# A change to a kernel

A Trainium2 kernel in raw Bass. Each change is traced through the code before it is run; then its result is given, and at the end why.

## The inputs

From the reference program:

~~~python
kernel_name = 'mk_vit_tower_d1_tok_img768_r4_4915f4'
~~~

The reference program's inputs, by name, type and shape:

~~~text
x: float32 [4, 3, 64, 64]
L0_tok_W0: float32 [64, 48]
L0_tok_b0: float32 [64]
L0_tok_W1: float32 [64, 192]
L0_tok_b1: float32 [64]
L0_tok_W2: float32 [64, 768]
L0_tok_b2: float32 [64]
L0_tok_Wf: float32 [192, 192]
L0_tok_bf: float32 [192]
L0_tok_idx0: int32 [4096]
L0_tok_idx1: int32 [1024]
L0_tok_idx2: int32 [256]
L0_attn_W_qkv: float32 [2304, 192]
L0_attn_W_out: float32 [192, 768]
L0_ffn_Wr: float32 [192, 8]
L0_ffn_w1: float32 [8, 192, 768]
L0_ffn_w3: float32 [8, 192, 768]
L0_ffn_w2: float32 [8, 768, 192]
L0_ffn_s1: float32 [192, 768]
L0_ffn_s3: float32 [192, 768]
L0_ffn_s2: float32 [768, 192]
~~~

## The kernel

This version passes the check below. Parts that the changes do not touch are left out, as marked.

~~~python
from contextlib import ExitStack
import numpy as np
import concourse.bass as bass
from concourse import mybir
ALU = mybir.AluOpType
ACT = mybir.ActivationFunctionType
AX = mybir.AxisListType
F32 = mybir.dt.float32
F32R = mybir.dt.float32r
I32 = mybir.dt.int32
P = 128
B = 4
CH = 3
GP = 16
EMB = 64
N1, C1 = 1024, 12
N2, C2 = 256, 48
X12 = 8 * B * C1 + 2 * B * C2
TOK = 256
N = B * TOK
NT = N // P
D = 192
KC = 2
TAIL = D - P
DW = P + 2 * TAIL
PLANES = 3
HEADS = 12
DH = 64
INNER = HEADS * DH
PAIRS = HEADS // 2
AHEAD = PAIRS // 2
LOGIT_GAIN = 8.0
EXPERTS = 8
FF = 768
FM = FF // P
CAP = 320
CT = (P, P, CAP - 2 * P)
SLOTS = EXPERTS * CAP
DROPPED = 8192.0
SHARED_CHUNK = 512
EW = 32 + EXPERTS
RSQRT_START = float(0x5F3759DF)
RW = DW + 2
INIT_ROWS = 5
TRASH = N
LN_EPS = 1e-5
W13 = 2 * FF
def vit_tower(nc, ins, out):
    with ExitStack() as ctx:
        def sem(name):
            return ctx.enter_context(nc.semaphore(name))
        def sb(name, shape, dt=F32, where=ctx):
            return where.enter_context(nc.sbuf_tensor(name, shape, dt))
        slots_in = nc.dram_tensor("slots_in", [SLOTS, RW], F32, kind="Internal").ap()
        bank = ctx.enter_context(nc.psum_tensor("bank", [P, 8, 512], F32))
# ... lines 56 to 77 left out
        mv2 = sb("mv2", [P, NT, 2])
        early = ExitStack()
        wq = sb("wq", [P, PLANES, 3 * INNER], F32R, early)
        wo = sb("wo", [P, PAIRS, D], F32, early)
        negmax = sb("negmax", [P, 3, 2], F32, early)
        rowsum = sb("rowsum", [P, 3, 2], F32, early)
        rinv = sb("rinv", [P, 3, 2], F32, early)
        tok = ExitStack()
        idx0 = sb("idx0_s", [P, 2 * GP], I32, tok)
# ... lines 87 to 102 left out
        bcat = sb("bcat", [P, 2], F32, tok)
        wft = sb("wft", [P, 2, D], F32, tok)
        x0t = sb("x0t", [GP * CH, 2, B, P], F32, tok)
        x1t = sb("x1t", [96, 2, B, 64], F32, tok)
        x2t = sb("x2t", [96, 8, B, 16], F32, tok)
        o1s = sb("o1s", [P, 2, EMB], F32, tok)
        o2s = sb("o2s", [EMB, EMB], F32, tok)
        cat_a = sb("cat_a", [P, 2, B, P], F32, tok)
        cat_b = sb("cat_b", [EMB + 1, 2, B, P], F32, tok)
        tok.close()
        xn = sb("xn", [P, 2, DW], F32, early)
        xt_hi = sb("xt_hi", [P, KC, TOK], F32R, early)
        xt_lo = sb("xt_lo", [P, KC, TOK], F32R, early)
        qs = sb("qs", [P, AHEAD, 2, TOK], F32R, early)
        ks = sb("ks", [P, AHEAD, 2, TOK], F32R, early)
        v = sb("v", [P, 2, INNER], F32, early)
        prob = sb("prob", [P, 3, 2, TOK], F32, early)
        prob_t = sb("prob_t", [P, 2, 2, TOK], F32, early)
        ot = sb("ot", [P, PAIRS, TOK], F32, early)
        early.close()
        late = ctx.enter_context(ExitStack())
        xs = sb("xs", [P, 2, NT, RW], F32, late)
        x2_hi = sb("x2_hi", [P, KC, N], F32R, late)
        hs = sb("hs", [P, FM, N], F32, late)
        gate = sb("gate", [P, 2, 512], F32, late)
        rk = sb("rk", [P, 2, NT, 4], F32, late)
        slot = sb("slot", [P, 2, NT], I32, late)
        base = sb("base", [P, 2, NT], F32, late)
        oh = sb("oh", [P, 2, NT, EW], F32, late)
        score = sb("score", [P, NT, EW], F32, late)
        big = [sb(f"rt{i}", [P, NT, EXPERTS], F32, late) for i in range(5)]
        sml = [sb(f"rs{i}", [P, NT], F32, late) for i in range(8)]
        ranking = ExitStack()
        oh_t = sb("oh_t", [P, 2, N], F32R, ranking)
        sc_t = sb("sc_t", [P, N], F32R, ranking)
        cmp = sb("cmp", [P, 2, N + P], F32, ranking)
        ranking.close()
        he = sb("he", [P, FM, CAP], F32, late)
        xd = sb("xd", [P, 2, 3, RW], F32, late)
        wn = sb("wn", [P, 2, 3, 2], F32, late)
        xd_hi = sb("xd_hi", [P, KC, CAP], F32R, late)
        xd_lo = sb("xd_lo", [P, KC, CAP], F32R, late)
        ye = sb("ye", [P, 2, 3, D], F32, late)
        consts_in = sem("consts_in")
        idx_in = sem("idx_in")
        wqkv_in = sem("wqkv_in")
        wo_in = sem("wo_in")
        wr_in = sem("wr_in")
        w2s_in = sem("w2s_in")
        idx12_in, x12_in = sem("idx12_in"), sem("x12_in")
        g0_in = [sem("g0_in_half0"), sem("g0_in_half1")]
        first_raw_in = [sem("first_raw_in_0"), sem("first_raw_in_1")]
        raw_in = [sem("raw_in_0"), sem("raw_in_1")]
        first_w2e_in = sem("first_w2e_in")
        w2e_in = [sem("w2e_in_0"), sem("w2e_in_1")]
        xd_in = [sem("xd_in_0"), sem("xd_in_1")]
        empty_ready = sem("empty_ready")
        slots_empty = sem("slots_empty")
        scattered = sem("scattered")
        out_base = sem("out_base")
        trash_zeroed = sem("trash_zeroed")
        added = [sem("added_0"), sem("added_1")]
        x12_split = sem("x12_split")
        picks = sem("picks")
        picked = sem("picked")
        picked_copied = sem("picked_copied")
# ... lines 169 to 177 left out
        xn_ready = sem("xn_ready")
        xt_done = sem("xt_done")
        xt_hi_ready = sem("xt_hi_ready")
        xt_lo_ready = sem("xt_lo_ready")
        proj_done = sem("proj_done")
        q_hi_ready = sem("q_hi_ready")
        k_hi_ready = sem("k_hi_ready")
        q_ready = sem("q_ready")
        k_ready = sem("k_ready")
        vproj_done = sem("vproj_done")
        v_ready = sem("v_ready")
        scores_done = [sem("scores_done_even"), sem("scores_done_odd")]
        max_ready = sem("max_ready")
        exp_done = sem("exp_done")
        norm_done = sem("norm_done")
        pt_done = sem("pt_done")
        pt_ready = sem("pt_ready")
        pv_done = sem("pv_done")
        o_ready = sem("o_ready")
        oproj_done = sem("oproj_done")
        resid_done = sem("resid_done")
        pool_hi = sem("pool_hi")
        pool_lo = sem("pool_lo")
        reg_waited = sem("reg_waited")
        raw_split = sem("raw_split")
        xn2_ready = sem("xn2_ready")
        xs1_ready = sem("xs1_ready")
        x2t_done = sem("x2t_done")
        x2_hi_ready = sem("x2_hi_ready")
        x2_lo_ready = sem("x2_lo_ready")
        wr_split = sem("wr_split")
        logits_done = sem("logits_done")
        lsh_ready = sem("lsh_ready")
        ex_ready = sem("ex_ready")
        topk_ready = sem("topk_ready")
        late_zeroed = sem("late_zeroed")
        sct_done = sem("sct_done")
# ... lines 215 to 230 left out
        STEPS = ["t2", "o2", "i2_0", "i2_1", "t1", "o1", "t0_0", "a_0", "t0_1a", "a_1a", "t0_1b", "a_1b"]
        STEP = {s: i + 1 for i, s in enumerate(STEPS)}
        FUSED_AT = (((2, 0), (2, 1), (3, 0), (3, 1)), ((6, 0), (1, 0), (3, 0), (3, 1)))
        NPRE = 6
        X2_BANK = (6, 7, 6, 1)
        MSTEPS = [(c, m) for c in range(N // SHARED_CHUNK) for m in range(FM)]
        GROUPS = [(k, g) for k in range(2) for g in range(NT // 4)]
        block = ctx.enter_context(nc.Block())
        @block.sync
        def _(sp):
# ... lines 241 to 250 left out
            sp.dma_start(raw_qkv, ins["wqkv"]).then_inc(wqkv_in, 16)
            sp.dma_start(wo[:], ins["wo"]).then_inc(wo_in, 16)
            sp.wait_ge(scattered, 16 * 2 * NT)
            def load_slots(e, par):
                full = slots_in[bass.ds(e * CAP, 2 * P), :].rearrange("(t p) d -> p t d", p=P)
                sp.dma_start(xd[:, par, 0:2, :], full).then_inc(xd_in[par], 16)
                sp.dma_start(xd[0:CT[2], par, 2, :], slots_in[bass.ds(e * CAP + 2 * P, CT[2]), :]).then_inc(xd_in[par], 16)
            def load_up(e, par):
                sp.wait_ge(raw_split, e + 2)
                sp.dma_start(raw[:, 1 - par], ins["w13"][bass.ds(e + 2, 1)].rearrange("o p c -> (o p) c")).then_inc(raw_in[1 - par], 16)
            def load_down(e, par):
                sp.wait_ge(ye_done, 3 * e + 3)
                sp.dma_start(w2e[:, par], ins["w2"][bass.ds(e + 2, 1)].rearrange("o p m d -> (o p) m d")).then_inc(w2e_in[par], 16)
# ... lines 264 to 284 left out
        def _(pool):
# ... lines 286 to 292 left out
            def split(n, dst):
                src = raw[:, n % 2]
                pool.wait_ge(first_raw_in[n % 2], 16 if n < 2 else 16 * (1 + 2 * KC))
                nc.gpsimd.tensor_scalar(dst[:, 0:2].rearrange("p c n -> p (c n)"), src, 1.0, 0.0, ALU.mult, ALU.add).then_inc(pool_hi, 1)
                pool.wait_ge(pool_hi, n + 1)
                nc.gpsimd.tensor_tensor(dst[:, 2], src[:, 0:W13], dst[:, 0].bitcast(F32), ALU.subtract).then_inc(pool_lo, 1)
                pool.wait_ge(pool_lo, n + 1)
                nc.gpsimd.tensor_tensor(dst[TAIL:P, 1], src[TAIL:P, W13:2 * W13], dst[TAIL:P, 1].bitcast(F32), ALU.subtract).then_inc(raw_split, 1)
                pool.wait_ge(raw_split, n + 1)
            pool.wait_ge(g0_in[0], 16 * GP)
# ... lines 303 to 335 left out
            def add_rows(e, par, before=None):
                if before is not None:
                    pool.wait_ge(added[1 - par], before)
                for s, rows in enumerate(CT):
                    pool.wait_ge(ye_copied, 3 * e + s + 1)
                    pool.sem_inc(reg_waited, 1)
                    nc.gpsimd.indirect_dma_start(out=out, out_offset=bass.IndirectOffsetOnAxis(ap=wn[0:rows, par, s, 1:2].bitcast(I32), axis=0),
                                                 in_=ye[0:rows, par, s, :], in_offset=None,
                                                 compute_op=ALU.add).then_inc(added[par], 16)
            def next_hi(e, par, landed):
                pool.wait_ge(raw_in[1 - par], 16 * landed)
                pool.wait_ge(gu_done, len(MSTEPS) + FM * e + FM)
                pool.sem_inc(reg_waited, 1)
                nc.gpsimd.tensor_scalar(we[:, par, 0:2].rearrange("p c n -> p (c n)"), raw[:, 1 - par], 1.0, 0.0, ALU.mult, ALU.add).then_inc(pool_hi, 1)
# ... lines 350 to 364 left out
        def _(pe):
            mm = nc.tensor.matmul
            def product(dst, w, x_hi, x_lo):
                mm(dst, w[:, 2], x_hi[:, 0], start=True, stop=False)
                mm(dst, w[:, 0], x_lo[:, 0], start=False, stop=False)
                mm(dst, w[:, 1], x_lo[:, 1], start=False, stop=False)
                mm(dst, w[:, 1], x_hi[:, 1], start=False, stop=False)
                return mm(dst, w[:, 0], x_hi[:, 0], start=False, stop=True)
            def product_by_token(dst, x_hi, x_lo, w):
                mm(dst, x_hi[:, 0], w[:, 2], start=True, stop=False)
                mm(dst, x_lo[:, 0], w[:, 0], start=False, stop=False)
                mm(dst, x_lo[:, 1], w[:, 1], start=False, stop=False)
                mm(dst, x_hi[:, 1], w[:, 1], start=False, stop=False)
                return mm(dst, x_hi[:, 0], w[:, 0], start=False, stop=True)
# ... lines 379 to 403 left out
            for half in range(2):
                mm(bank[0:EMB, 6 + half, :], o2s[:], i2m[:, half], start=True, stop=True).then_inc(pe_tok, 1)
            pe.wait_ge(picks, 2)
            for half in range(2):
# ... lines 408 to 431 left out
            def turn_half(half, first, end):
                for b in range(first, end):
                    t = nc.tensor.transpose(bank[0:GP * CH, half, b * P:(b + 1) * P], s0[:, half, b], ident[:])
                t.then_inc(pe_tok, 1)
            def level_0(half, first, end, turned_half):
                pe.wait_ge(tok_copied, STEP[turned_half])
                mm(bank[0:EMB, 4 + half, first * P:end * P], w0t[:], x0t[:, half, first:end].rearrange("p b t -> p (b t)"),
                   start=True, stop=True).then_inc(pe_tok, 1)
            def fuse(half, images):
                for b in images:
                    bk, place = FUSED_AT[half][b]
                    dst = bank[:, bk, place * D:(place + 1) * D]
                    mm(dst, cat_a[:, half, b], wft[:, 0], start=True, stop=False)
                    t = mm(dst, cat_b[:, half, b], wft[0:EMB + 1, 1], start=False, stop=True)
                t.then_inc(fused, 1)
# ... lines 447 to 459 left out
            def turn_x(b):
                pe.wait_ge(xn_ready, b + 1)
                for c in range(KC):
                    for half in range(2):
                        t = nc.tensor.transpose(bank[:, 6, c * TOK + half * P:c * TOK + (half + 1) * P],
                                                xn[:, half, c * P:(c + 1) * P], ident[:])
                t.then_inc(xt_done, 1)
            def project(col):
                product(bank[:, 4, 0:TOK], wq[:, :, col:col + P], xt_hi, xt_lo).then_inc(proj_done, 1)
            def project_q(b, p, first=False):
                if not first:
                    pe.wait_ge(k_ready, PAIRS * b + p)
                if p == 0:
                    pe.wait_ge(xt_lo_ready, b + 1)
                project(p * P)
            def project_k(b, p):
                pe.wait_ge(q_ready, PAIRS * b + p + 1)
                project(INNER + p * P)
            def project_v(side, sh, bk):
                cols = slice(2 * INNER + side * (INNER // 2), 2 * INNER + (side + 1) * (INNER // 2))
                rows = slice(sh * P, (sh + 1) * P)
                product_by_token(bank[:, bk, 0:INNER // 2], xt_hi[:, :, rows], xt_lo[:, :, rows], wq[:, :, cols]).then_inc(vproj_done, 1)
            def scores(b, p, first=False):
                at = p % AHEAD
                pe.wait_ge(q_ready, PAIRS * b + p + 1)
                pe.wait_ge(k_ready, PAIRS * b + p + 1)
                if not first:
                    pe.wait_ge(exp_done, HEADS * b + 2 * p - 1)
                for half in range(2):
                    cols = slice(half * P, (half + 1) * P)
                    for i, (q_part, k_part) in enumerate(((1, 0), (0, 1), (0, 0))):
                        for side in range(2):
                            rows = slice(side * DH, (side + 1) * DH)
                            t = mm(bank[:, (2 * p + side) % 3, half * TOK:(half + 1) * TOK], qs[rows, at, q_part, cols], ks[rows, at, k_part],
                                   start=(i == 0), stop=(i == 2))
                            if half == 1 and i == 2:
                                t.then_inc(scores_done[side], 1)
            def turn_probs(b, hd):
                u = HEADS * b + hd
                pe.wait_ge(norm_done, u + 1)
                if hd:
                    pe.wait_ge(pt_ready, u)
                for sh in range(2):
                    for half in range(2):
                        t = nc.tensor.transpose(bank[:, 3, sh * TOK + half * P:sh * TOK + (half + 1) * P],
                                                prob[:, hd % 3, half, sh * P:(sh + 1) * P], ident[:])
                t.then_inc(pt_done, 1)
            def values(b, hd):
# ... lines 508 to 513 left out
                if hd % 2 == 0 and hd:
                    pe.wait_ge(o_ready, PAIRS * b + hd // 2)
                rows = slice(hd % 2 * DH, (hd % 2 + 1) * DH)
                for sh in range(2):
                    t = mm(bank[rows, 5, 0:TOK], v[:, sh, hd * DH:(hd + 1) * DH], prob_t[:, hd % 2, sh],
                           start=(sh == 0), stop=(sh == 1))
                t.then_inc(pv_done, 1)
            def project_out(b, half, bk):
                pe.wait_ge(o_ready, PAIRS * b + PAIRS)
                project_out_part(half, bk, range(PAIRS)).then_inc(oproj_done, 1)
            turn_x(0)
            pe.wait_ge(tok_copied, STEP["a_1b"])
            fuse(1, (1,))
            pe.wait_ge(wq_split, 2)
            project_q(0, 0, first=True)
            project_v(0, 0, 7)
            project_k(0, 0)
            pe.wait_ge(xt_lo_ready, 1)
            project_v(0, 1, 6)
            project_q(0, 1)
            pe.wait_ge(h_in, 3)
            fuse(1, (2, 3))
            project_k(0, 1)
            scores(0, 0, first=True)
            project_q(0, 2)
            pe.wait_ge(h_in, 5)
            pe.wait_ge(wo_in, 16)
            project_k(0, 2)
            scores(0, 1)
            turn_probs(0, 0)
            def image(b, last, first=False):
                for hd in range(HEADS):
                    if hd and hd % 2 == 0 and hd < HEADS - 2:
                        scores(b, hd // 2 + 1)
                    elif hd == HEADS - 2 and not last:
                        scores(b + 1, 0)
                    if hd < 2 * AHEAD:
                        (project_k if hd % 2 else project_q)(b, AHEAD + hd // 2)
                    elif hd > 2 * AHEAD and not last:
                        (project_q if hd % 2 else project_k)(b + 1, (hd - 2 * AHEAD - 1) // 2)
                    elif hd > HEADS - 4 and last:
                        turn_x2(hd - (HEADS - 3))
                    if hd == 2 * AHEAD - 1 and not last:
                        pe.wait_ge(v_ready, 4 * b + 4)
                        turn_x(b + 1)
                    if hd:
                        turn_probs(b, hd)
                    if hd == 3:
                        pe.wait_ge(v_ready, 4 * b + 1)
                        project_v(1, 0, 7)
                    if hd == 4:
                        pe.wait_ge(v_ready, 4 * b + 2)
                        project_v(1, 1, 6)
                    if hd > 0:
                        values(b, hd - 1)
                    if hd < 2 and not first:
                        pe.wait_ge(v_ready, 4 * b + 1 + hd)
                        project_out(b - 1, hd, 7 - hd)
                    if hd == 9 and not last:
                        project_v(0, 0, 7)
                    if hd == 10 and not last:
                        project_v(0, 1, 6)
                if not last:
                    project_k(b + 1, AHEAD - 1)
                    scores(b + 1, 1)
                    values(b, HEADS - 1)
                    turn_probs(b + 1, 0)
                else:
                    pe.wait_ge(o_ready, PAIRS * B - 1)
                    project_out_part(0, 4, range(PAIRS - 1))
                    values(b, HEADS - 1)
                    pe.wait_ge(x2_lo_ready, 2)
                    project_out_part(1, 7, range(PAIRS - 1))
                    pe.wait_ge(o_ready, PAIRS * B)
                    project_out_part(0, 4, (PAIRS - 1,)).then_inc(oproj_done, 1)
                    project_out_part(1, 7, (PAIRS - 1,)).then_inc(oproj_done, 1)
            def project_out_part(half, bk, pairs):
                for p in pairs:
                    t = mm(bank[:, bk, 0:D], ot[:, p, half * P:(half + 1) * P], wo[:, p], start=(p == 0), stop=(p == PAIRS - 1))
                return t
            def turn_x2(q):
                pe.wait_ge(xn2_ready, 2 * q + 2)
                if q == 0:
                    pe.wait_ge(v_ready, 4 * B)
                if q == 2:
                    pe.wait_ge(x2_lo_ready, 1)
                for c in range(KC):
                    for i in range(2):
                        t = nc.tensor.transpose(bank[:, X2_BANK[q], c * TOK + i * P:c * TOK + (i + 1) * P],
                                                xs[:, 0, 2 * q + i, c * P:(c + 1) * P], ident[:])
                t.then_inc(x2t_done, 1)
            image(0, False, first=True)
            with pe.Fori(1, B - 1) as b:
                image(b, False)
            image(B - 1, True)
            def logits(tiles):
                for t in tiles:
                    rows = slice(t * P, (t + 1) * P)
                    x = product_by_token(bank[:, 0, t * EXPERTS:(t + 1) * EXPERTS], x2_hi[:, :, rows], x2_lo[:, :, rows], wr)
                return x
            def hidden(n, weights, m, x_hi, x_lo, cols, w):
                pair = 4 + 2 * (m % 2)
                if not (isinstance(n, int) and n < 2):
                    pe.wait_ge(hid_ready, n - 1)
                for half in range(2):
                    at = half * FF + m * P
                    t = product(bank[:, pair + half, 0:w], weights[:, :, at:at + P], x_hi[:, :, cols], x_lo[:, :, cols])
                t.then_inc(gu_done, 1)
            def shared_hidden(n):
                c, m = MSTEPS[n]
                hidden(n, ws, m, x2_hi, x2_lo, slice(c * SHARED_CHUNK, (c + 1) * SHARED_CHUNK), SHARED_CHUNK)
            pe.wait_ge(raw_split, 1)
            pe.wait_ge(wr_split, 2)
# ... lines 627 to 646 left out
            x.then_inc(sct_done, 1)
            def shared_out(t, bk):
                for m in range(FM):
                    x = mm(bank[:, bk, 0:D], hs[:, m, t * P:(t + 1) * P], w2s[:, m], start=(m == 0), stop=(m == FM - 1))
                x.then_inc(ys_done, 1)
            n = NPRE
            pe.wait_ge(late_zeroed, 4)
            pe.wait_ge(w2s_in, 16)
            for i in range(2 * NT):
# ... lines 656 to 661 left out
                for half in range(2):
                    x = mm(bank[:, b0 + half, :], oh_t[:, k, t * P:(t + 1) * P], sc_t[:, half * 512:(half + 1) * 512],
                           start=True, stop=True)
                x.then_inc(rank_rows, 1)
# ... lines 666 to 680 left out
            def turn_slots(e, par, first=False):
                if first:
                    pe.wait_ge(ys_read, NT)
                else:
                    pe.wait_ge(xd_lo_ready, e)
                pe.wait_ge(xd_in[par], 32 * (e // 2 + 1) if isinstance(e, int) else 32 * (e_pair[0] + 1))
                for c in range(KC):
                    for s, rows in enumerate(CT):
                        t = nc.tensor.transpose(bank[:, c, s * P:s * P + rows], xd[0:rows, par, s, c * P:(c + 1) * P],
                                                ident[0:rows, 0:rows])
                t.then_inc(xdt_done, 1)
# ... lines 692 to 726 left out
        def _(sc):
            fn = nc.scalar.activation
            def copied(step, *ops):
                sc.wait_ge(pe_tok, STEP[step])
                for x in ops:
                    last = x()
                last.then_inc(tok_copied, 1)
            def grouped_rows(dst, src, g):
                return fn(dst.rearrange("p b (g c) -> p g b c", g=g), src.rearrange("p (g b c) -> p g b c", g=g, b=dst.shape[1]), ACT.Copy)
            sc.wait_ge(picked, 1)
            fn(x2p[:].rearrange("p q n -> p (q n)"), bank[0:2 * C2, 6, :], ACT.Copy).then_inc(picked_copied, 1)
            sc.wait_ge(turned, 1)
            for q in range(2):
                x = grouped_rows(s2g[:, 2 * q:2 * q + 2], bank[:, 7, q * 4 * C2:(q + 1) * 4 * C2], 2)
            x.then_inc(grouped, 1)
            copied("t2", lambda: fn(x2t[:].rearrange("p g b t -> p b g t"), bank[0:96, 0, :].rearrange("p (b g t) -> p b g t", b=B, g=8), ACT.Copy))
            copied("o2", lambda: fn(o2s[:], bank[0:EMB, 2, 0:EMB], ACT.Copy))
            sc.wait_ge(consts_in, 16 * 12)
            for half in range(2):
                copied(f"i2_{half}", lambda: fn(cat_b[0:EMB, half].rearrange("p b t -> p (b t)"), bank[0:EMB, 6 + half, :],
                                                ACT.Identity, bias=bcat[0:EMB, 1:2]))
            for half in range(2):
                sc.wait_ge(picked, 2 + half)
                fn(x1p[:, half * 512:(half + 1) * 512], bank[0:B * C1, 4 + half, :], ACT.Copy).then_inc(picked_copied, 1)
            sc.wait_ge(turned, 2)
            grouped_rows(s1g[:], bank[:, 0, 0:8 * B * C1], 8).then_inc(grouped, 1)
            copied("t1", lambda: fn(x1t[:].rearrange("p c b t -> p b c t"), bank[0:96, 1, :].rearrange("p (b c t) -> p b c t", b=B, c=2), ACT.Copy))
            copied("o1", lambda: fn(o1s[:].rearrange("p q e -> p (q e)"), bank[:, 3, 0:2 * EMB], ACT.Copy))
            def copy_half(step, half, first, end):
                copied(step, lambda: fn(x0t[:, half, first:end].rearrange("p b t -> p (b t)"), bank[0:GP * CH, half, first * P:end * P], ACT.Copy))
            def copy_level_0(step, half, first, end):
                copied(step, lambda: fn(cat_a[:, half, first:end].rearrange("p b t -> p (b t)"), bank[:, 4 + half, first * P:end * P],
                                        ACT.Identity, bias=bcat[:, 0:1]))
            def copy_h(n, half, b, images):
                bk, place = FUSED_AT[half][b]
                sc.wait_ge(fused, n)
                fn(h[:].rearrange("p (b i) d -> p i b d", i=2)[:, half, b:b + images],
                   bank[:, bk, place * D:(place + images) * D].rearrange("p (b d) -> p b d", b=images), ACT.Copy).then_inc(h_in, 1)
            copy_half("t0_0", 0, 0, B)
            copy_level_0("a_0", 0, 0, B)
# ... lines 767 to 773 left out
            def copy_x(b):
                sc.wait_ge(xt_done, b + 1)
                fn(xt_hi[:].rearrange("p c t -> p (c t)"), bank[:, 6, :], ACT.Copy).then_inc(xt_hi_ready, 1)
            def hi_part(b, p, n, dst, scale, done):
                sc.wait_ge(proj_done, HEADS * b + n)
                if not (isinstance(b, int) and b == 0 and p < AHEAD):
                    for side in range(2):
                        sc.wait_ge(scores_done[side], PAIRS * b + p - AHEAD + 1)
                fn(dst, bank[:, 4, 0:TOK], ACT.Copy, scale=scale).then_inc(done, 1)
            def copy_q(b, p):
                hi_part(b, p, 2 * p + 1, qs[:, p % AHEAD, 0], LOGIT_GAIN, q_hi_ready)
            def copy_k(b, p):
                hi_part(b, p, 2 * p + 2, ks[:, p % AHEAD, 0], 1.0, k_hi_ready)
            def copy_v(n, side, sh, bk):
                sc.wait_ge(vproj_done, n)
                fn(v[:, sh, side * (INNER // 2):(side + 1) * (INNER // 2)], bank[:, bk, 0:INNER // 2], ACT.Copy).then_inc(v_ready, 1)
            def exps(b, hd):
                sc.wait_ge(max_ready, HEADS * b + hd + 1)
                at = hd % 3
                for half in range(2):
                    last = fn(prob[:, at, half], bank[:, at, half * TOK:(half + 1) * TOK], ACT.Exp,
                              bias=negmax[:, at, half:half + 1], accum_out=rowsum[:, at, half:half + 1])
                last.then_inc(exp_done, 1)
            def copy_probs(b, hd):
                u = HEADS * b + hd
                sc.wait_ge(pt_done, u + 1)
                if hd >= 2:
                    sc.wait_ge(pv_done, u - 1)
                fn(prob_t[:, hd % 2].rearrange("p s t -> p (s t)"), bank[:, 3, :], ACT.Copy).then_inc(pt_ready, 1)
            def copy_o(b, p):
                sc.wait_ge(pv_done, HEADS * b + 2 * p + 2)
                fn(ot[:, p], bank[:, 5, 0:TOK], ACT.Copy).then_inc(o_ready, 1)
            copy_x(0)
            copy_h(4, 1, 1, 1)
            copy_q(0, 0)
            copy_v(1, 0, 0, 7)
            copy_k(0, 0)
            copy_v(2, 0, 1, 6)
            copy_q(0, 1)
            copy_h(5, 1, 2, 2)
            copy_k(0, 1)
            exps(0, 0)
            copy_q(0, 2)
            exps(0, 1)
            copy_k(0, 2)
            exps(0, 2)
            copy_probs(0, 0)
            def image(b, last):
                for hd in range(HEADS):
                    if hd < 2 * AHEAD:
                        (copy_k if hd % 2 else copy_q)(b, AHEAD + hd // 2)
                    elif hd > 2 * AHEAD and not last:
                        (copy_q if hd % 2 else copy_k)(b + 1, (hd - 2 * AHEAD - 1) // 2)
                    if 0 < hd < HEADS - 2:
                        exps(b, hd + 2)
                    elif hd and not last:
                        exps(b + 1, hd + 2 - HEADS)
                    if hd > HEADS - 4 and last:
                        copy_x2(hd - (HEADS - 3))
                    if hd == 2 * AHEAD - 1 and not last:
                        sc.wait_ge(proj_done, HEADS * (b + 1))
                        copy_x(b + 1)
                    if hd:
                        copy_probs(b, hd)
                    if hd == 3:
                        copy_v(4 * b + 3, 1, 0, 7)
                    if hd == 4:
                        copy_v(4 * b + 4, 1, 1, 6)
                    if hd >= 2 and hd % 2 == 0:
                        copy_o(b, hd // 2 - 1)
                    if hd == 9 and not last:
                        sc.wait_ge(pv_done, HEADS * b + HEADS // 2)
                        copy_v(4 * b + 5, 0, 0, 7)
                    if hd == 10 and not last:
                        copy_v(4 * b + 6, 0, 1, 6)
                if not last:
                    copy_k(b + 1, AHEAD - 1)
                copy_o(b, PAIRS - 1)
                if not last:
                    exps(b + 1, 2)
                    copy_probs(b + 1, 0)
            def copy_x2(q):
                sc.wait_ge(x2t_done, q + 1)
                fn(x2_hi[:, :, q * TOK:(q + 1) * TOK], bank[:, X2_BANK[q], :].rearrange("p (c t) -> p c t", c=KC), ACT.Copy).then_inc(x2_hi_ready, 1)
            with sc.Fori(0, B - 1) as b:
                image(b, False)
            image(B - 1, True)
            def silu(n, m, w):
                sc.wait_ge(gu_done, n + 1)
                if not (isinstance(n, int) and n < 2):
                    sc.wait_ge(hid_ready, n - 1)
                fn(gate[:, m % 2, 0:w], bank[:, 4 + 2 * (m % 2), 0:w], ACT.Silu).then_inc(gate_ready, 1)
            for n in range(NPRE):
                silu(n, MSTEPS[n][1], SHARED_CHUNK)
                if n == 1:
                    copy_x2(3)
                    sc.wait_ge(xn2_ready, NT)
                    fn(xs[:, 1, :, 0:DW], xs[:, 0, :, 0:DW], ACT.Copy).then_inc(xs1_ready, 1)
                if n == 2:
                    sc.wait_ge(lsh_ready, 1)
                    fn(big[1][:], big[0][:], ACT.Exp).then_inc(ex_ready, 1)
            sc.wait_ge(late_zeroed, 4)
            sc.wait_ge(sct_done, 1)
            fn(sc_t[0:EW], bank[0:EW, 0:2, :].rearrange("p a c -> p (a c)"), ACT.Copy).then_inc(sct_copied, 1)
            sc.wait_ge(sct_done, 2)
            fn(oh_t[0:EW, 0], bank[0:EW, 2:4, :].rearrange("p a c -> p (a c)"), ACT.Copy).then_inc(sct_copied, 1)
            sc.wait_ge(sct_done, 3)
            fn(oh_t[0:EW, 1], bank[0:EW, 0:2, :].rearrange("p a c -> p (a c)"), ACT.Copy).then_inc(sct_copied, 1)
            for n in range(NPRE, len(MSTEPS)):
                silu(n, MSTEPS[n][1], SHARED_CHUNK)
            def split_slots(e):
                sc.wait_ge(xdt_done, e + 1)
                fn(xd_hi[:], bank[:, 0:KC, 0:CAP], ACT.Copy).then_inc(xd_hi_ready, 1)
            def copy_out(e, par, stored=None):
                if stored is not None:
                    sc.wait_ge(added[par], stored)
                for s, rows in enumerate(CT):
                    sc.wait_ge(ye_done, 3 * e + s + 1)
                    fn(ye[0:rows, par, s], bank[0:rows, 2 + (3 * par + s) % 2, 0:D], ACT.Copy,
                       scale=wn[0:rows, par, s, 0:1]).then_inc(ye_copied, 1)
            def expert(e, par, last, stored=None):
                for m in range(FM):
                    silu(len(MSTEPS) + FM * e + m, m, CAP)
                if not last:
                    split_slots(e + 1)
                copy_out(e, par, stored)
# ... lines 900 to 908 left out
        def _(vec):
# ... lines 910 to 913 left out
            def step(x):
                x.then_inc(dve, 1)
                steps[0] += 1
                vec.wait_ge(dve, offset[0] + steps[0])
            vec.wait_ge(x12_in, 16)
            nc.vector.tensor_copy(x12_hi[:], x12[:]).then_inc(x12_split, 1)
            vec.wait_ge(x12_split, 1)
            tt(x12_lo[:], x12[:], x12_hi[:].bitcast(F32), ALU.subtract).then_inc(x12_split, 1)
            vec.wait_ge(idx12_in, 32)
            for k in range(2):
# ... lines 924 to 929 left out
            def split_lo(src, dst, cols, signal):
                tt(dst[:, 2, cols], src[:, 0, cols], dst[:, 0, cols].bitcast(F32), ALU.subtract)
                tt(dst[TAIL:P, 1, cols], src[TAIL:P, 1, cols], dst[TAIL:P, 1, cols].bitcast(F32), ALU.subtract).then_inc(signal, 1)
            vec.wait_ge(wr_in, 16)
            nc.vector.tensor_copy(wr[:, 0:KC], wr_raw[:]).then_inc(wr_split, 1)
            vec.wait_ge(wr_split, 1)
            split_lo(wr_raw, wr, slice(0, EXPERTS), wr_split)
            vec.wait_ge(empty_ready, 1)
            vec.wait_ge(consts_in, 16 * 12)
# ... lines 939 to 942 left out
            vec.wait_ge(wq_split, 1)
            split_lo(raw_qkv, wq, slice(0, 3 * INNER), wq_split)
            def regroup(half):
                vec.wait_ge(g0_in[half], 16 * GP)
                nc.vector.tensor_copy(s0[:, half].rearrange("p b (g c) -> p b g c", g=GP),
                                      g0[:, half].rearrange("p g (b c) -> p b g c", b=B)).then_inc(grouped_0, 1)
            def inv_std(m, a, n):
                cols = slice(a, a + n)
                var, y, t, half_v = ve[:, cols], rstd[:, cols], nt1[:, cols], hv[:, cols]
                newton = [lambda: tt(t, y, y, ALU.mult), lambda: tt(t, t, half_v, ALU.mult), lambda: stt(y, t, 1.5, y, ALU.add, ALU.mult)]
                return [lambda: ts(var, m[:, cols, 1], LN_EPS, None, ALU.add),
                        lambda: ts(y.bitcast(I32), var.bitcast(I32), 1, None, ALU.arith_shift_right),
                        lambda: ts(y.bitcast(I32), y.bitcast(I32), -1.0, RSQRT_START, ALU.mult, ALU.add),
                        lambda: ts(half_v, var, -0.5, None, ALU.mult)] + 3 * newton
            def moments_of(t):
                return [lambda: nc.vector.bn_stats(stats[:, t], h[:, t]),
                        lambda: nc.vector.bn_aggr(mv[:, t], stats[:, t])]
            def aggregate(t):
                return lambda: nc.vector.bn_aggr(mv2[:, t], stats2[:, t])
            def settle():
                vec.wait_ge(dve, offset[0] + steps[0])
            def tick(n=1):
                for _ in range(n):
                    if chain:
                        settle()
                        chain.pop(0)().then_inc(dve, 1)
                        steps[0] += 1
            def run(fs):
                for f in fs:
                    step(f())
# ... lines 973 to 978 left out
            def normalize(b):
                for half in range(2):
                    t = 2 * b + half
                    m = mv[:, bass.ds(t, 1), 0]
                    r = rstd[:, bass.ds(t, 1)]
                    for to, cols in ((slice(0, D), slice(0, D)), (slice(D, DW), slice(P, D))):
                        x = ts(xn[:, half, to], h[:, bass.ds(t, 1), cols].rearrange("p o d -> p (o d)"), m, r, ALU.subtract, ALU.mult)
                x.then_inc(xn_ready, 1)
            def rest_x(b):
                vec.wait_ge(xt_hi_ready, b + 1)
                tt(xt_lo[:].rearrange("p c t -> p (c t)"), bank[:, 6, :], xt_hi[:].rearrange("p c t -> p (c t)").bitcast(F32),
                   ALU.subtract).then_inc(xt_lo_ready, 1)
            def rest_q(b, p):
                at = p % AHEAD
                vec.wait_ge(q_hi_ready, PAIRS * b + p + 1)
                stt(qs[:, at, 1], bank[:, 4, 0:TOK], LOGIT_GAIN, qs[:, at, 0].bitcast(F32), ALU.mult, ALU.subtract).then_inc(q_ready, 1)
            def rest_k(b, p):
                at = p % AHEAD
                vec.wait_ge(k_hi_ready, PAIRS * b + p + 1)
                tt(ks[:, at, 1], bank[:, 4, 0:TOK], ks[:, at, 0].bitcast(F32), ALU.subtract).then_inc(k_ready, 1)
            def head_max(b, hd):
                vec.wait_ge(scores_done[hd % 2], PAIRS * b + hd // 2 + 1)
                nc.vector.tensor_reduce(negmax[:, hd % 3], bank[:, hd % 3, :].rearrange("p (h s) -> p h s", h=2), AX.X, ALU.max,
                                        negate=True).then_inc(max_ready, 1)
            def head_norm(b, hd):
                vec.wait_ge(exp_done, HEADS * b + hd + 1)
                at = hd % 3
                step(nc.vector.reciprocal(rinv[:, at], rowsum[:, at]))
                for half in range(2):
                    x = ts(prob[:, at, half], prob[:, at, half], rinv[:, at, half:half + 1], None, ALU.mult)
                x.then_inc(norm_done, 1)
            normalize(0)
            rest_x(0)
            rest_q(0, 0)
            rest_k(0, 0)
            rest_q(0, 1)
            rest_k(0, 1)
            head_max(0, 0)
            rest_q(0, 2)
            head_max(0, 1)
            head_norm(0, 0)
            rest_k(0, 2)
            head_max(0, 2)
            head_norm(0, 1)
            def add_heads(b, half, bk):
                vec.wait_ge(oproj_done, 2 * b + half + 1)
                ht = h[:, bass.ds(2 * b + half, 1)].rearrange("p o d -> p (o d)")
                st = stats2[:, bass.ds(2 * b + half, 1)].rearrange("p o d -> p (o d)")
                tt(ht, bank[:, bk, 0:D], ht, ALU.add).then_inc(resid_done, 1)
                vec.wait_ge(resid_done, 2 * b + half + 1)
                step(nc.vector.bn_stats(st, ht))
            def image(b, last, first=False):
                if first:
                    vec.wait_ge(h_in, 5)
                    for t in (2, 3):
                        chain.extend(moments_of(t))
                    chain.extend(inv_std(mv, 2, 2))
                    others = [f for t in range(4, NT) for f in moments_of(t)] + inv_std(mv, 4, NT - 4)
                for hd in range(HEADS):
                    if 0 < hd < HEADS - 2:
                        head_max(b, hd + 2)
                    elif hd and not last:
                        head_max(b + 1, hd + 2 - HEADS)
                    tick(2)
                    if 0 < hd < HEADS - 1:
                        head_norm(b, hd + 1)
                    elif hd and not last:
                        head_norm(b + 1, 0)
                    tick(1)
                    if hd < 2 * AHEAD:
                        (rest_k if hd % 2 else rest_q)(b, AHEAD + hd // 2)
                    elif hd > 2 * AHEAD and not last:
                        (rest_q if hd % 2 else rest_k)(b + 1, (hd - 2 * AHEAD - 1) // 2)
                    tick(3 if hd < 3 else last)
                    if hd in (1, 2) and not first:
                        add_heads(b - 1, hd - 1, 8 - hd)
                    if hd == 2 and last:
                        chain.extend(aggregate(t) for t in range(NT - 2))
                        chain.extend(inv_std(mv2, 0, NT - 2))
                    if hd == 3 and not last:
                        if first:
                            assert not chain
                            settle()
                            chain.extend(others)
                        vec.wait_ge(xt_done, b + 1)
                        normalize(b + 1)
                    if hd == 2 * AHEAD - 1 and not last:
                        rest_x(b + 1)
                    if hd == 8 and last:
                        assert not chain
                        settle()
                        vec.wait_ge(proj_done, HEADS * B)
                    if HEADS - 4 <= hd < HEADS - 1 and last:
                        for t in range(2):
                            normalize_2(2 * (hd - (HEADS - 4)) + t)
                    if hd > HEADS - 4 and last:
                        rest_x2(hd - (HEADS - 3))
                if first:
                    assert not chain
                    settle()
                if not last:
                    rest_k(b + 1, AHEAD - 1)
                    head_max(b + 1, 2)
                    head_norm(b + 1, 1)
                else:
                    add_heads(b, 0, 4)
                    add_heads(b, 1, 7)
            def normalize_2(t):
                ts(xs[:, 0, t, 0:D], h[:, t], mv2[:, t, 0:1], rstd[:, t:t + 1], ALU.subtract, ALU.mult)
                ts(xs[:, 0, t, D:DW], h[:, t, P:D], mv2[:, t, 0:1], rstd[:, t:t + 1], ALU.subtract, ALU.mult).then_inc(xn2_ready, 1)
            def rest_x2(q):
                vec.wait_ge(x2_hi_ready, q + 1)
                cols = slice(q * TOK, (q + 1) * TOK)
                tt(x2_lo[:, :, cols], bank[:, X2_BANK[q], :].rearrange("p (c t) -> p c t", c=KC), x2_hi[:, :, cols].bitcast(F32),
                   ALU.subtract).then_inc(x2_lo_ready, 1)
            image(0, False, first=True)
            before = steps[0]
            per_image = HEADS + 2
            with vec.Fori(1, B - 1) as b:
                offset[0] = per_image * (b - 1)
                image(b, False)
            assert steps[0] - before == per_image
            offset[0] = per_image * (B - 3)
            image(B - 1, True)
# ... lines 1103 to 1107 left out
            def wide(x):
                return x.unsqueeze(2).to_broadcast([P, NT, EXPERTS])
            def mul_hidden(n, m, dst, w):
                vec.wait_ge(gate_ready, n + 1)
                tt(dst, gate[:, m % 2, 0:w], bank[:, 5 + 2 * (m % 2), 0:w], ALU.mult).then_inc(hid_ready, 1)
            done = [0]
            def shared_mul():
                n = done[0]
                if n < len(MSTEPS):
                    c, m = MSTEPS[n]
                    mul_hidden(n, m, hs[:, m, c * SHARED_CHUNK:(c + 1) * SHARED_CHUNK], SHARED_CHUNK)
                    done[0] += 1
# ... lines 1120 to 1131 left out
            step(nc.vector.tensor_reduce(m1, lg, AX.X, ALU.max))
            tt(ls, lg, wide(m1), ALU.subtract).then_inc(lsh_ready, 1)
            vec.wait_ge(ex_ready, 1)
            ex = big[1][:]
            step(nc.vector.tensor_reduce(s1, ex, AX.X, ALU.add))
            step(nc.vector.reciprocal(r1, s1))
            step(tt(pr, ex, wide(r1), ALU.mult))
            def choose(k, vals, top, idx):
                step(nc.vector.tensor_reduce(top, vals, AX.X, ALU.max))
                step(tt(key, vals, wide(top), ALU.is_lt))
                step(stt(key, key, float(EXPERTS), iota8[:], ALU.mult, ALU.add))
                step(nc.vector.tensor_reduce(idx, key, AX.X, ALU.min))
                tt(oh[:, k, :, 32:EW], iota8[:], wide(idx), ALU.is_equal)
                step(tt(chosen[k], iota8[:], wide(idx), ALU.is_equal))
            vec.wait_ge(late_zeroed, 2)
            choose(0, pr, p1, i1)
# ... lines 1148 to 1150 left out
            shared_mul()
            step(tt(tmp, p1, p2, ALU.add))
            step(ts(tmp, tmp, 1e-9, None, ALU.max))
            step(nc.vector.reciprocal(r1, tmp))
            step(tt(xs[:, 0, :, DW], p1, r1, ALU.mult))
            step(tt(xs[:, 1, :, DW], p2, r1, ALU.mult))
            step(tt(ls, chosen[0], wide(xs[:, 0, :, DW]), ALU.mult))
            step(tt(key, chosen[1], wide(xs[:, 1, :, DW]), ALU.mult))
            step(tt(ls, ls, key, ALU.add))
            step(tt(tmp8, chosen[0], chosen[1], ALU.add))
            stt(score[:, :, 32:EW], tmp8, -1.0, ls, ALU.add, ALU.add)
# ... lines 1162 to 1167 left out
            tt(sc_t[32:EW], bank[32:EW, 0:2, :].rearrange("p a c -> p (a c)"), sc_t[32:EW].bitcast(F32),
               ALU.subtract).then_inc(sc_lo_ready, 1)
            def add_shared(t, bk):
                vec.wait_ge(ys_done, t + 1)
                tt(h[:, t], bank[:, bk, 0:D], h[:, t], ALU.add).then_inc(ys_read, 1)
            n_group = 0
            for i in range(2 * NT):
# ... lines 1175 to 1192 left out
                if t % 4 == 3:
# ... lines 1194 to 1198 left out
                    step(tt(s, s, r, ALU.add))
                    tt(slot[:, k, g], s, base[:, k, g], ALU.add).then_inc(slot_ready, 1)
                    n_group += 1
                    vec.wait_ge(slot_ready, n_group)
# ... lines 1203 to 1205 left out
            def rest_slots(e, par, added_before=None):
                vec.wait_ge(xd_hi_ready, e + 1)
                if added_before is not None:
                    vec.wait_ge(added[par], added_before)
                nc.vector.tensor_copy(wn[:, par, 0:2], xd[:, par, 0:2, DW:RW])
                nc.vector.tensor_copy(wn[0:CT[2], par, 2], xd[0:CT[2], par, 2, DW:RW])
                tt(xd_lo[:], bank[:, 0:KC, 0:CAP], xd_hi[:].bitcast(F32), ALU.subtract).then_inc(xd_lo_ready, 1)
            def next_lo(e, par, m):
                w = W13 // (FM // 2)
                cols = slice(m // 2 * w, (m // 2 + 1) * w)
                src, dst = raw[:, par].rearrange("p (c n) -> p c n", c=KC), we[:, 1 - par]
                if m == 0:
                    vec.wait_ge(pool_hi, e + 3)
                if m % 2 == 0:
                    tt(dst[:, 2, cols], src[:, 0, cols], dst[:, 0, cols].bitcast(F32), ALU.subtract)
                else:
                    x = tt(dst[TAIL:P, 1, cols], src[TAIL:P, 1, cols], dst[TAIL:P, 1, cols].bitcast(F32), ALU.subtract)
                    if m == FM - 1:
                        x.then_inc(raw_split, 1)
            def expert(e, par, added_before=None, splits=True):
                if not (isinstance(e, int) and e == 0):
                    vec.wait_ge(ye_done, 3 * e)
                for m in range(FM):
                    mul_hidden(len(MSTEPS) + FM * e + m, m, he[:, m], CAP)
                    if splits:
                        next_lo(e, par, m)
                if not (isinstance(e, int) and e == EXPERTS - 1):
                    rest_slots(e + 1, 1 - par, added_before)
# ... lines 1234 to 1241 left out
def _interp(n_in, n_out):
    pos = (np.arange(n_out, dtype=np.float32) + np.float32(0.5)) * np.float32(n_in / n_out) - np.float32(0.5)
    pos = np.clip(pos, 0.0, n_in - 1).astype(np.float32)
    i0 = np.floor(pos).astype(np.int64)
    i1 = np.minimum(i0 + 1, n_in - 1)
    w = (pos - i0).astype(np.float32)
    m = np.zeros((n_in, n_out), np.float32)
    m[i0, np.arange(n_out)] += np.float32(1.0) - w
    m[i1, np.arange(n_out)] += w
    return m
def _layout(x, W0, b0, W1, b1, W2, b2, Wf, bf, idx0, idx1, idx2, Wqkv, Wout, Wr, w1, w3, w2, s1, s3, s2):
    def patches(p):
        n = 64 // p
        return x.reshape(B, CH, n, p, n, p).transpose(2, 4, 0, 3, 5, 1).reshape(n * n, B * p * p * CH)
# ... lines 1256 to 1282 left out
    rows = np.arange(P * INIT_ROWS).reshape(P, INIT_ROWS)
# ... lines 1284 to 1288 left out
    def chunks(w):
        tail = np.concatenate([w[..., P:, :], w[..., P:, :]], -2)
        return np.stack([w[..., 0:P, :], tail], -2)
# ... lines 1292 to 1299 left out
def kernel(x, L0_tok_W0, L0_tok_b0, L0_tok_W1, L0_tok_b1, L0_tok_W2, L0_tok_b2, L0_tok_Wf, L0_tok_bf,
# ... lines 1301 to 1309 left out
    ins = {k: nc.dram_tensor(f"in_{k}", a.shape, mybir.dt.from_np(a.dtype), kind="ExternalInput").ap() for k, a in arrays.items()}
    out = nc.dram_tensor("out_tokens", (N + CAP, D), F32, kind="ExternalOutput").ap()
# ... lines 1312 to 1315 left out
~~~

## The check

Each version is built for the chip and then run in the instruction-level simulator with its race detector on. The run must end, and the outputs must be finite and agree with the reference within bounds. A version can fail by a data race, a semaphore race, a deadlock, NaN or inf, wrong values, a read of memory that it has not written, or a refusal by the build. The simulator fills memory that was never written with NaN and refuses most reads of bytes that still belong to an earlier tile. The race detector takes semaphore waits and drains, with what follows from them, as order. Queue order serves between TensorE's matmuls and transposes, except in the row-tile case below; on another engine it does not order a compute instruction's write after an earlier compute instruction's read, whatever the distance. It also counts as data races, when nothing orders them, two engines on one PSUM bank and 32-partition quadrant, reads included; two matmuls from different row tiles of one tiling mode into one bank and quadrant; and two Pool instructions in which different Q7 cores both read or both write the same 16 partitions, the cores being counted from each operand's start partition. A wait on an engine's compute instruction covers its earlier compute instructions. Most reads of SBUF or PSUM bytes last written under another tensor's name are refused, padding included.

## Change 1, to the kernel above

~~~diff
--- before.py
+++ after.py
@@ -118,7 +118,8 @@
         v = sb("v", [P, 2, INNER], F32, early)
         prob = sb("prob", [P, 3, 2, TOK], F32, early)
         prob_t = sb("prob_t", [P, 2, 2, TOK], F32, early)
-        ot = sb("ot", [P, PAIRS, TOK], F32, early)
+        ot = sb("ot", [P, 2, PAIRS, TOK], F32R, early)
+        wos = sb("wos", [P, 2, PAIRS, D], F32R, early)
         early.close()
         late = ctx.enter_context(ExitStack())
         xs = sb("xs", [P, 2, NT, RW], F32, late)
@@ -147,6 +148,8 @@
         idx_in = sem("idx_in")
         wqkv_in = sem("wqkv_in")
         wo_in = sem("wo_in")
+        wo_hi_ready = sem("wo_hi_ready")
+        wo_split = sem("wo_split")
         wr_in = sem("wr_in")
         w2s_in = sem("w2s_in")
         idx12_in, x12_in = sem("idx12_in"), sem("x12_in")
@@ -193,6 +196,7 @@
         pt_done = sem("pt_done")
         pt_ready = sem("pt_ready")
         pv_done = sem("pv_done")
+        o_hi_ready = sem("o_hi_ready")
         o_ready = sem("o_ready")
         oproj_done = sem("oproj_done")
         resid_done = sem("resid_done")
@@ -537,7 +541,6 @@
             scores(0, 0, first=True)
             project_q(0, 2)
             pe.wait_ge(h_in, 5)
-            pe.wait_ge(wo_in, 16)
             project_k(0, 2)
             scores(0, 1)
             turn_probs(0, 0)
@@ -589,7 +592,10 @@
                     project_out_part(1, 7, (PAIRS - 1,)).then_inc(oproj_done, 1)
             def project_out_part(half, bk, pairs):
                 for p in pairs:
-                    t = mm(bank[:, bk, 0:D], ot[:, p, half * P:(half + 1) * P], wo[:, p], start=(p == 0), stop=(p == PAIRS - 1))
+                    rows = slice(half * P, (half + 1) * P)
+                    for i, (o_part, w_part) in enumerate(((0, 1), (1, 0), (0, 0))):
+                        t = mm(bank[:, bk, 0:D], ot[:, o_part, p, rows], wos[:, w_part, p],
+                               start=(p == 0 and i == 0), stop=(p == PAIRS - 1 and i == 2))
                 return t
             def turn_x2(q):
                 pe.wait_ge(xn2_ready, 2 * q + 2)
@@ -602,6 +608,7 @@
                         t = nc.tensor.transpose(bank[:, X2_BANK[q], c * TOK + i * P:c * TOK + (i + 1) * P],
                                                 xs[:, 0, 2 * q + i, c * P:(c + 1) * P], ident[:])
                 t.then_inc(x2t_done, 1)
+            pe.wait_ge(wo_split, 1)
             image(0, False, first=True)
             with pe.Fori(1, B - 1) as b:
                 image(b, False)
@@ -802,7 +809,7 @@
                 fn(prob_t[:, hd % 2].rearrange("p s t -> p (s t)"), bank[:, 3, :], ACT.Copy).then_inc(pt_ready, 1)
             def copy_o(b, p):
                 sc.wait_ge(pv_done, HEADS * b + 2 * p + 2)
-                fn(ot[:, p], bank[:, 5, 0:TOK], ACT.Copy).then_inc(o_ready, 1)
+                fn(ot[:, 0, p], bank[:, 5, 0:TOK], ACT.Copy).then_inc(o_hi_ready, 1)
             copy_x(0)
             copy_h(4, 1, 1, 1)
             copy_q(0, 0)
@@ -812,6 +819,8 @@
             copy_q(0, 1)
             copy_h(5, 1, 2, 2)
             copy_k(0, 1)
+            sc.wait_ge(wo_in, 16)
+            fn(wos[:, 0], wo[:], ACT.Copy).then_inc(wo_hi_ready, 1)
             exps(0, 0)
             copy_q(0, 2)
             exps(0, 1)
@@ -996,6 +1005,9 @@
                 at = p % AHEAD
                 vec.wait_ge(k_hi_ready, PAIRS * b + p + 1)
                 tt(ks[:, at, 1], bank[:, 4, 0:TOK], ks[:, at, 0].bitcast(F32), ALU.subtract).then_inc(k_ready, 1)
+            def rest_o(b, p):
+                vec.wait_ge(o_hi_ready, PAIRS * b + p + 1)
+                tt(ot[:, 1, p], bank[:, 5, 0:TOK], ot[:, 0, p].bitcast(F32), ALU.subtract).then_inc(o_ready, 1)
             def head_max(b, hd):
                 vec.wait_ge(scores_done[hd % 2], PAIRS * b + hd // 2 + 1)
                 nc.vector.tensor_reduce(negmax[:, hd % 3], bank[:, hd % 3, :].rearrange("p (h s) -> p h s", h=2), AX.X, ALU.max,
@@ -1020,6 +1032,8 @@
             rest_k(0, 2)
             head_max(0, 2)
             head_norm(0, 1)
+            vec.wait_ge(wo_hi_ready, 1)
+            tt(wos[:, 1], wo[:], wos[:, 0].bitcast(F32), ALU.subtract).then_inc(wo_split, 1)
             def add_heads(b, half, bk):
                 vec.wait_ge(oproj_done, 2 * b + half + 1)
                 ht = h[:, bass.ds(2 * b + half, 1)].rearrange("p o d -> p (o d)")
@@ -1050,6 +1064,8 @@
                     elif hd > 2 * AHEAD and not last:
                         (rest_q if hd % 2 else rest_k)(b + 1, (hd - 2 * AHEAD - 1) // 2)
                     tick(3 if hd < 3 else last)
+                    if hd >= 2 and hd % 2 == 0:
+                        rest_o(b, hd // 2 - 1)
                     if hd in (1, 2) and not first:
                         add_heads(b - 1, hd - 1, 8 - hd)
                     if hd == 2 and last:
@@ -1078,9 +1094,11 @@
                     settle()
                 if not last:
                     rest_k(b + 1, AHEAD - 1)
+                    rest_o(b, PAIRS - 1)
                     head_max(b + 1, 2)
                     head_norm(b + 1, 1)
                 else:
+                    rest_o(b, PAIRS - 1)
                     add_heads(b, 0, 4)
                     add_heads(b, 1, 7)
             def normalize_2(t):
~~~

### Trace

1. The hunks in order.
 - `ot` grows from `[P, PAIRS, TOK]` F32 (6144 B a partition) to `[P, 2, PAIRS, TOK]` F32R (12288 B). New `wos` `[P, 2, PAIRS, D]` F32R takes 9216 B. Both are in `early`.
 - New semaphores: `wo_hi_ready`, `wo_split`, `o_hi_ready`.
 - PE drops `pe.wait_ge(wo_in, 16)`. `project_out_part` runs three matmuls per pair. PE waits `wo_split` 1 before `image(0, ...)`.
 - ACT: `copy_o` writes `ot[:, 0, p]` and increments `o_hi_ready`. After `copy_k(0, 1)` it waits `wo_in` and writes `wos[:, 0]`.
 - DVE: `rest_o` reads bank 5, writes `ot[:, 1, p]`, increments `o_ready`. `wos[:, 1]` is written after `head_norm(0, 1)`. `rest_o` runs at hd 2, 4, 6, 8, 10 and at the image's end.

2. Operands. The new matmuls take two F32R operands, 128 partitions of contraction, 192 moving columns, output `bank[:, bk, 0:D]` = 768 B of one 2 KiB bank. `rest_o` has one PSUM input and one SBUF input, both from partition 0. That meets the limit of one PSUM tensor input that the Trainium skill gives in its PSUM page. The split of `wo` has two SBUF inputs, both from partition 0. Every F32R half is written through an F32R output, the form `copy_k` and `rest_k` use. Legal.

3. Is every byte of `wos` and `ot` written before it is read? `fn(wos[:, 0], wo[:], ...)` covers half 0. The DVE subtract waits `wo_hi_ready` 1, covers half 1 and increments `wo_split`. PE waits `wo_split` 1, so both halves are covered. DVE's own read of `wo` is ordered after its DMA through ACT's `wo_in` wait. PE no longer reads `wo`, so the dropped wait leaves no printed read uncovered.

4. Could `wos` land on live `tok` bytes? `tok` closes before `xn`, so overlap is possible. ACT writes `wos` after `copy_h(5, 1, 2, 2)`, which waits `fused` 5, signalled by the last fuse on `cat_a`, `cat_b` and `wft`. The earlier token stages feed that fuse, and PE matmuls complete in order. The printed readers are finished.

5. Late tensors over the new bytes, taking offsets from the start of `early` and ignoring padding: `wq` ends at 27648, `wo` at 32256, the three statistics near 32328, `prob_t` at 67144, `ot` at 79432 and `wos` at 88648. In `late`, `sc_t` is 67328–71424, `cmp` 71424–80640, `ye` 78176–82784. `sc_t` already met the old `ot` (67144–73288), so its clear needed an order after the output projection; that clear is left out. `cmp` belongs to ranking, after `logits`, and `ye` to the experts. PE reads `wos` last in `project_out_part(1, 7, (PAIRS - 1,))`, before `logits`. The printed lines leave no open overlap.

6. Space. The late stack reaches about 82784 B, so growth is at most about 5.7 KiB above it. Other allocations are left out, so no total can be formed.

7. Does `rest_o` race with PE on bank 5? For b=0, pair 0, `values(0, 0)` and `values(0, 1)` give `pv_done` 2. `copy_o(0, 0)` waits 2 and gives `o_hi_ready` 1; `rest_o(0, 0)` waits 1 and gives `o_ready` 1. `values(0, 2)` waits `o_ready` 0 + 2//2 = 1. Thus ACT's read precedes DVE's, and PE rewrites after both. Head 3 follows head 2 on PE. For `values(b, 0)` with b ≥ 1 the hd condition skips the wait, but at hd 0 PE has run `project_out(b - 1, 0, 7)`, waiting `o_ready` 6b. Closed.

8. Reuse of `ot`. `copy_o(1, 0)` waits `pv_done` 14, from `values(1, 1)` at hd 2, after both `project_out(0, ...)` calls at hd 0 and 1. The skill's tensor page says matmuls complete in program order, so their reads are over. PE had waited `o_ready` 6, so DVE's reads of `ot[:, 0]` are over too. `rest_o` follows through `o_hi_ready`.

9. Can the start deadlock? PE stops at `wo_split`. DVE first needs `head_max(0, 2)`: `scores(0, 1)`, issued earlier, waits `exp_done` 1. `head_norm(0, 1)` needs `exps(0, 1)`, whose scores come from `scores(0, 0)`. `rest_k(0, 2)` needs `project_k(0, 2)`, issued earlier. ACT's `wo_in` comes from a DMA issued before SP's `scattered` wait. ACT's later `copy_probs(0, 0)` needs only PE's earlier turn. No cycle.

10. Can DVE block inside an image? At hd 2, `rest_o(b, 0)` needs ACT's hd 2 `copy_o`, hence PE's `values(b, 1)` at hd 2. Before it PE runs `turn_probs(b, 2)`, needing `norm_done` of head 2, produced by DVE at hd 1. ACT's `exps(b, 4)` needs `head_max(b, 4)`, earlier in DVE's hd 2. `values(b, 2)` at PE hd 3 then gets `o_ready`.
 At hd 8, PE's `project_k(b+1, 0)` needs `rest_q(b+1, 0)` from DVE hd 7. At hd 10, `scores(b+1, 0)` needs `rest_k(b+1, 0)` from hd 8, `project_k(b+1, 1)` needs `rest_q` from hd 9, and `turn_probs(b, 10)` needs `head_norm` from hd 9. All precede the blocked `rest_o`.

11. Image ends. Not last: `rest_o(b, 5)` needs `values(b, 11)`, behind `project_k(b+1, 2)` (needs `rest_q` from hd 11) and `scores(b+1, 1)` (needs `rest_k(b+1, 1)` from hd 10 and `exps(b+1, 0)`). ACT's `exps(b+1, 2)` comes after `copy_o`, so DVE's later `head_max` blocks nothing.
 Last image: at hd 10 PE's `turn_x2(1)` needs `xn2_ready` 4, given by DVE at hd 9. At hd 11 `turn_x2(2)` needs 6, given after `rest_o(3, 4)`. Then PE waits `o_ready` 23, from hd 10, runs five pairs and `values(3, 11)`, and `rest_o(3, 5)` gives 24. `x2_lo_ready` 2 comes from hd 10. No cycle.

12. Does the step count shift? `rest_o` and the `wo` split do not call `step`, so `per_image = HEADS + 2`, `offset` and the chain assertions are unaffected.

13. Arithmetic. Parts (0,1), (1,0), (0,0) give hi·lo + lo·hi + hi·hi, leaving only lo·lo. `start` is true at p=0, i=0 alone, so the split last projection starts bank 4 and bank 7 once each and pair 5 accumulates. `values` between them writes bank 5, so neither open group loses its written bits.

14. The reuse of `wo` by `hs` (24704–49280) follows DVE's wait on `oproj_done`; PE had waited `wo_split`, and DVE had waited `wo_hi_ready`, so both new reads of `wo` are ordered.

15. No fault was found. The riskiest access is DVE's second read of bank 5, closed by `values` waiting on `o_ready`, now raised by `rest_o`. What remains is unseen space and left-out waits; the forecast is a pass.

Verdict before the run: it passes the check (chance of passing: 85 in 100).

### Result

The version passed the check. It also gave the right result on a Trainium2 chip.

## Why change 1 passed

A near version deadlocked:

~~~text
DeadlockException: Deadlock detected!
simulate(): machine quiescent with 17 timeline(s) still parked — deadlock:
  Core 0: DVE waits for ACT, ACT waits for PE, PE waits for DVE.
  The program has branches, so an instruction said to be still to come may never run.
  Core 0: DVE is stuck at I-3559 (TensorTensor, kernel.py:1007): k_hi_ready (Sem147) is 2 and must be >= 3. ACT I-2858 (Activation, k
~~~

From that version to this one:

~~~diff
--- before.py
+++ after.py
@@ -542,5 +542,4 @@
             project_q(0, 2)
             pe.wait_ge(h_in, 5)
-            pe.wait_ge(wo_split, 1)
             project_k(0, 2)
             scores(0, 1)
@@ -610,4 +609,5 @@
                                                 xs[:, 0, 2 * q + i, c * P:(c + 1) * P], ident[:])
                 t.then_inc(x2t_done, 1)
+            pe.wait_ge(wo_split, 1)
             image(0, False, first=True)
             with pe.Fori(1, B - 1) as b:
~~~

The place most likely to break is the new start-up wait. DVE makes `wo_split` only after its prologue: `rest_k(0, 2)`, `head_max(0, 2)` and `head_norm(0, 1)` come first, then `tt(wos[:, 1], wo[:], ...)`. PE must therefore issue everything that prologue needs before it waits. The passing version places `pe.wait_ge(wo_split, 1)` directly before `image(0, False, first=True)`, after `project_k(0, 2)`, `scores(0, 1)` and `turn_probs(0, 0)`.

The near version waited before `project_k(0, 2)`. DVE's `rest_k(0, 2)` waits for `k_hi_ready` 0 + 2 + 1 = 3. ACT raises it in `copy_k(0, 2)`, which waits for `proj_done` 6, and the sixth increment is that withheld `project_k(0, 2)`. The message agrees: DVE waits for ACT, ACT for PE, PE for DVE, with `k_hi_ready` at 2 where 3 is needed. The rule comes from the code: a wait must not precede, on its own queue, an instruction that its increment depends on.

The other new order holds too: `rest_o` raises `o_ready` after both reads of bank 5, and PE waits on it before it rewrites the bank for the next pair: in `values` within an image, and in `project_out` before the next image's first pair.

The trace in hindsight. The forecast was right. Step 9 decided it: it walked from `wo_split` back through `head_max(0, 2)`, `rest_k(0, 2)` and `project_k(0, 2)`, "issued earlier", which is exactly the order the near version breaks. Step 15 ranked the second read of bank 5 as riskiest; steps 7, 10 and 11 close that access and its waits. Step 4 leaned on partly unprinted token stages, step 5 on a left-out clear of `sc_t`, and step 6 could form no total; the pass settles the space doubt for the build, and the two overlap doubts for the simulator, while the chip run gave the right result.

To carry over. When a one-time preparation is inserted into engine prologues and another engine waits for it, list everything the producing engine runs before it. Check that the waiting engine issues every instruction those steps depend on ahead of its wait.
